# A change to a kernel

A Trainium2 kernel in Tile for eight cores. Each change is traced through the code before it is run; then its result is given, and at the end why.

## The reference

~~~python
import numpy as np
import jax
import jax.numpy as jnp
def _softmax(x, axis=-1):
    return jax.nn.softmax(x, axis=axis)
def _gelu(x):
    return jax.nn.gelu(x, approximate=True)
def _silu(x):
    return jax.nn.silu(x)
def _sigmoid(x):
    return jax.nn.sigmoid(x)
def _layernorm(x, axis=-1, eps=1e-5):
    m = jnp.mean(x, axis=axis, keepdims=True)
    v = jnp.var(x, axis=axis, keepdims=True)
    return (x - m) / jnp.sqrt(v + eps)
def _scatter_add(tgt, idx, src, axis=0):
    return tgt.at[idx].add(src)
def _segment_sum(src, seg, n):
    return jax.ops.segment_sum(src, seg, n)
kernel_name = 'mk_adj_ffn_d1_adj_512_6ccd2b'
def setup_float32(seed: int = 0):
    np.random.seed(seed)
    _w = jnp.asarray
    def _rec_inputs():
        import jax
        import jax.numpy as jnp
        _gk = jax.random.key(0)
        x = -0.0002928 + 1 * jax.random.normal(jax.random.fold_in(_gk, 1), (3327, 512), jnp.float32)
        _a = jax.random.bernoulli(jax.random.fold_in(_gk, 2), 0.00480914, (3327, 3327))
        _a = jnp.logical_or(_a, jnp.swapaxes(_a, -1, -2))
        _a = jnp.logical_or(_a, jnp.eye(3327, dtype=bool))
        _af = _a.astype(jnp.float32)
        _af = _af * jax.random.uniform(jax.random.fold_in(_gk, 3), (3327, 3327), jnp.float32, 0.05, 1)
        adj = _af
        return x, adj
    x, adj = _rec_inputs()
    def _L0_gnn_setup():
        import jax, jax.numpy as jnp
        import numpy as np
        N = 8192
        IN_C = 512
        OUT_C = 512
        key = jax.random.key(0)
        k1, k2, k3 = jax.random.split(key, 3)
        x = jax.random.normal(k1, (N, IN_C), dtype=jnp.float32)
        adj = jax.random.uniform(k2, (N, N), dtype=jnp.float32)
        w = jax.random.uniform(k3, (IN_C, OUT_C), dtype=jnp.float32)
        return {'x': x, 'adj': adj, 'w': w}
    _L0_gnn_all = _L0_gnn_setup()
    _L0_gnn_in = {k: v for k, v in _L0_gnn_all.items() if k in ('w', )}
    del _L0_gnn_all
    def _L0_ffn_setup():
        import jax, jax.numpy as jnp
        import numpy as np
        E = 8
        TOP_K = 2
        D = 512
        H = 1024
        B, S = (16, 4096)
        key = jax.random.key(0)
        ks = jax.random.split(key, 10)
        sd = lambda fan_in: 1.0 / np.sqrt(fan_in)
        x = jax.random.normal(ks[0], (B, S, D), dtype=jnp.float32)
        gw1 = jax.random.uniform(ks[1], (D, D // 2), jnp.float32, -sd(D), sd(D))
        gb1 = jnp.zeros((D // 2,), jnp.float32)
        gw2 = jax.random.uniform(ks[2], (D // 2, E), jnp.float32, -sd(D // 2), sd(D // 2))
        gb2 = jnp.zeros((E,), jnp.float32)
        we1 = jax.random.uniform(ks[3], (E, D, H), jnp.float32, -sd(D), sd(D))
        be1 = jnp.zeros((E, H), jnp.float32)
        we2 = jax.random.uniform(ks[4], (E, H, D), jnp.float32, -sd(H), sd(H))
        be2 = jnp.zeros((E, D), jnp.float32)
        return {'x': x, 'gw1': gw1, 'gb1': gb1, 'gw2': gw2, 'gb2': gb2, 'we1': we1, 'be1': be1, 'we2': we2, 'be2': be2}
    _L0_ffn_all = _L0_ffn_setup()
    _L0_ffn_in = {k: v for k, v in _L0_ffn_all.items() if k in ('gw1', 'gb1', 'gw2', 'gb2', 'we1', 'be1', 'we2', 'be2', )}
    del _L0_ffn_all
    return {
        "x": x,
        "adj": adj,
        "L0_gnn_w": _L0_gnn_in["w"],
        "L0_ffn_gw1": _L0_ffn_in["gw1"],
        "L0_ffn_gb1": _L0_ffn_in["gb1"],
        "L0_ffn_gw2": _L0_ffn_in["gw2"],
        "L0_ffn_gb2": _L0_ffn_in["gb2"],
        "L0_ffn_we1": _L0_ffn_in["we1"],
        "L0_ffn_be1": _L0_ffn_in["be1"],
        "L0_ffn_we2": _L0_ffn_in["we2"],
        "L0_ffn_be2": _L0_ffn_in["be2"],
    }
def reference_float32(x, adj, L0_gnn_w, L0_ffn_gw1, L0_ffn_gb1, L0_ffn_gw2, L0_ffn_gb2, L0_ffn_we1, L0_ffn_be1, L0_ffn_we2, L0_ffn_be2):
    import jax
    import jax.numpy as jnp
    def _L0_gnn_ref(x, adj, w):
        import jax, jax.numpy as jnp
        import numpy as np
        N = 8192
        IN_C = 512
        OUT_C = 512
        A = adj + jnp.eye(adj.shape[0], dtype=adj.dtype)
        deg = jnp.sum(A, axis=1)
        d_inv_sqrt = jax.lax.rsqrt(deg)
        A_hat = A * d_inv_sqrt[:, None] * d_inv_sqrt[None, :]
        mm_1 = A_hat @ x
        return jax.nn.elu(mm_1 @ w)
    def _L0_ffn_ref(x, gw1, gb1, gw2, gb2, we1, be1, we2, be2):
        import jax, jax.numpy as jnp
        import numpy as np
        E = 8
        TOP_K = 2
        D = 512
        H = 1024
        B, S = (16, 4096)
        b, s, d = x.shape
        xf = x.reshape(-1, d)
        T = xf.shape[0]
        gate_logits = jax.nn.relu(xf @ gw1 + gb1) @ gw2 + gb2
        gate_weights = jax.nn.softmax(gate_logits, axis=-1)
        top_w, top_idx = jax.lax.top_k(gate_weights, TOP_K)
        top_w = jax.nn.softmax(top_w, axis=-1)
        combine = jnp.zeros((T, E), dtype=xf.dtype)
        combine = combine.at[jnp.arange(T)[:, None], top_idx].add(top_w)
        out = jnp.zeros_like(xf)
        for e in range(E):
            h = jax.nn.gelu(xf @ we1[e] + be1[e], approximate=False)
            y = h @ we2[e] + be2[e]
            out = out + combine[:, e:e + 1] * y
        return out.reshape(b, s, d)
    x = x + _L0_gnn_ref(_layernorm(x, axis=-1), adj, L0_gnn_w)
    x = x + _L0_ffn_ref((_layernorm(x, axis=-1))[None], L0_ffn_gw1, L0_ffn_gb1, L0_ffn_gw2, L0_ffn_gb2, L0_ffn_we1, L0_ffn_be1, L0_ffn_we2, L0_ffn_be2)[0]
    return x
_drawn_inputs = setup_float32
def setup_float32(seed=0):
    import zlib
    import numpy as np
    out = dict(_drawn_inputs(seed))
    spreads = {'L0_ffn_gb1': (0.0, 0.1),
     'L0_ffn_gb2': (0.0, 0.1),
     'L0_ffn_be1': (0.0, 0.468),
     'L0_ffn_be2': (0.0, 0.1)}
    factors = {}
    for name, (base, spread) in spreads.items():
        noise = np.random.default_rng([zlib.crc32(name.encode()), seed]).standard_normal(out[name].shape)
        drawn = base * np.exp(spread * noise) if base else spread * noise
        out[name] = jnp.asarray(drawn.astype(out[name].dtype))
    for name, factor in factors.items():
        out[name] = (out[name] * factor).astype(out[name].dtype)
    return out
def setup_inputs():
    return {k: jnp.asarray(v).astype(jnp.bfloat16) for k, v in setup_float32(0).items()}
def reference(**inputs):
    out = reference_float32(**{k: v.astype(jnp.float32) for k, v in inputs.items()})
    return jax.tree.map(lambda v: v.astype(jnp.bfloat16), out)
~~~

## The kernel

This version passes the check below. Parts that the changes do not touch are left out, as marked.

~~~python
import concourse.bass as bass
import concourse.tile as tile
from concourse import mybir
from concourse.libnrt import PhysicalAddress, get_dma_mask_from_physical, logical_to_physical_core_id
BF = mybir.dt.bfloat16
F32 = mybir.dt.float32
U32 = mybir.dt.uint32
I32 = mybir.dt.int32
AF = mybir.ActivationFunctionType
OP = mybir.AluOpType
AX = mybir.AxisListType
ET = mybir.EngineType
N = 3327
D = 512
T = 416
P4 = 104
NC26 = 26
E = 8
H = 1024
NS = 208
NMIN = 56
WARM0 = 0
G8 = [list(range(8))]
ORDER = list(range(8))
def input_shard_spec():
    return {}
def kernel(tc, ins, outs):
# ... lines 28 to 36 left out
    with ExitStack() as st:
        st.enter_context(tc.manual_schedule(engines={ET.SP, ET.PE, ET.DVE, ET.Activation, ET.Pool}))
        cst = st.enter_context(tc.sbuf_pool(name="cst", bufs=1))
        wpool = st.enter_context(tc.sbuf_pool(name="wpool", bufs=1))
        pk = st.enter_context(tc.sbuf_pool(name="pk", bufs=1))
        psp = st.enter_context(tc.psum_pool(name="psp", bufs=1))
        PS = psp.tile([128, 8, 512], F32, name="PS")
        def B(b, p, n):
            return PS[0:p, b, 0:n]
        def Bh(b, p, n):
            return PS[0:p, b, :].bitcast(BF)[:, 0:n]
        W01 = wpool.tile([128, 2, 8192], BF, name="W01")
        We = {0: W01[:, 0, :], 1: W01[:, 1, :]}
        for e in range(2, 8):
            We[e] = wpool.tile([128, 8192], BF, name=f"We{e}")[:]
        W1 = {e: We[e][:, 0:4096].rearrange("p (c n) -> p c n", c=4) for e in range(E)}
        W2 = {e: We[e][:, 4096:8192].rearrange("p (c n) -> p c n", c=8) for e in range(E)}
        A = [We[4 + k // 2][0:P4, (k % 2) * 4096:(k % 2) * 4096 + N + 1] for k in range(4)]
        def xt(c, p0=0, p1=128):
            return We[6 + c // 13][p0:p1, (c % 13) * 512:(c % 13) * 512 + 512]
        ph = ExitStack()
        pa = ph.enter_context(tc.sbuf_pool(name="pa", bufs=1))
        tmp = ph.enter_context(tc.sbuf_pool(name="tmp", bufs=2))
        nc.scalar.preload_act_table_set("natural_log_exp_and_others")
        adjv = adj[bass.ds(base, T), :].rearrange("(p k) c -> p k c", k=4)
        xo = pk.tile([P4, 4, D], BF, name="xo")
# ... lines 63 to 69 left out
        brow = pa.tile([66, 128], BF, name="brow")
# ... lines 71 to 75 left out
        ones = cst.tile([128, 128], BF, name="ones")
        nc.vector.memset(ones[:], 1.0)
        ident = cst.tile([128, 128], BF, name="ident")
        nc.gpsimd.affine_select(out=ident[:], in_=ones[:], pattern=[[-1, 128]], base=0,
                                channel_multiplier=1, compare_op=OP.is_equal, fill=0.0)
        one1 = cst.tile([128, 1], F32, name="one1")
        nc.vector.memset(one1[:], 1.0)
        eps1 = cst.tile([128, 1], F32, name="eps1")
        nc.vector.memset(eps1[:], 1e-5)
        nhalf = cst.tile([128, 1], F32, name="nhalf")
        nc.gpsimd.memset(nhalf[:], -0.5)
        zw = cst.tile([128, 512], BF, name="zw")
# ... lines 88 to 90 left out
        hks = pk.tile([128, 4, 4 * NS + P4], BF, name="hks")
        nc.vector.memset(hks[:, :, 4 * NS:4 * NS + P4], 0.0)
        onef = pa.tile([P4, 128], F32, name="onef")
        nc.vector.memset(onef[:], 1.0)
        nc.scalar.dma_start(out=We[7][127:128, 0:12 * 512], in_=xl[:, 13 * 512:25 * 512])
        def loadx(c0, c1):
            w0 = (c0 % 13) * 512
            nc.sync.dma_start(out=We[6 + c0 // 13][0:127, w0:w0 + (c1 - c0) * 512], in_=xv[:, c0 * 512:c1 * 512])
# ... lines 99 to 101 left out
        g2 = pa.tile([128, 2, 8], BF, name="g2")
        nc.scalar.dma_start(out=g2[:], in_=gw2[:, :].rearrange("(c p) n -> p c n", p=128))
        b2row = pa.tile([1, 8], BF, name="b2row")
        nc.scalar.dma_start(out=b2row[:], in_=gb2[:].rearrange("(o n) -> o n", o=1))
        be2s = pk.tile([8, D], BF, name="be2s")
        nc.scalar.dma_start(out=be2s[:], in_=be2[:, :])
        wg = pa.tile([128, 4, D], BF, name="wg")
        g1 = pa.tile([128, 4, 256], BF, name="g1")
        sel = cst.tile([128, 2], F32, name="sel")
        nc.gpsimd.iota(sel[:], pattern=[[1, 2]], base=0, channel_multiplier=0, allow_small_or_imprecise_dtypes=True)
        tt = cst.tile([P4, 4], F32, name="tt")
        nc.gpsimd.iota(tt[:], pattern=[[1, 4]], base=0, channel_multiplier=4, allow_small_or_imprecise_dtypes=True)
        i17 = cst.tile([P4, 17], F32, name="i17")
        nc.gpsimd.iota(i17[:], pattern=[[26, 17]], base=0, channel_multiplier=0, allow_small_or_imprecise_dtypes=True)
        i26 = cst.tile([P4, 26], F32, name="i26")
        nc.gpsimd.iota(i26[:], pattern=[[1, 26]], base=0, channel_multiplier=0, allow_small_or_imprecise_dtypes=True)
        iota8 = cst.tile([P4, 8], F32, name="iota8")
        nc.gpsimd.iota(iota8[:], pattern=[[1, 8]], base=0, channel_multiplier=0, allow_small_or_imprecise_dtypes=True)
        tri = cst.tile([128, 128], BF, name="tri")
        nc.gpsimd.affine_select(out=tri[:], in_=ones[:], pattern=[[1, 128]], base=0,
                                channel_multiplier=-1, compare_op=OP.is_gt, fill=0.0)
        iotas = cst.tile([128, NS], BF, name="iotas")
        nc.gpsimd.iota(iotas[:], pattern=[[1, NS]], base=0, channel_multiplier=0,
                       allow_small_or_imprecise_dtypes=True)
        shv = cst.tile([128, 1], F32, name="shv")
        nc.vector.tensor_copy(shv[:], sel[:, bass.ds(sh, 1)])
        nc.vector.tensor_scalar(out=tt[:], in0=tt[:], scalar1=shv[0:P4, 0:1], scalar2=None, op0=OP.subtract)
        ge = cst.tile([P4, 4, 17], F32, name="ge")
        Lq = cst.tile([P4, 4, 16], F32, name="Lq")
        qv = cst.tile([P4, 4], F32, name="qv")
        Rc = cst.tile([P4, 4, 26], F32, name="Rc")
# ... lines 133 to 139 left out
        mv = pa.tile([P4, 2, 2], F32, name="mv")
        vr = pa.tile([P4, 4], F32, name="vr")
        nm = pa.tile([P4, 4], F32, name="nm")
        rv = pa.tile([P4, 4], F32, name="rv")
        for k in range(2):
            bs = pa.tile([P4, 6], F32, name=f"bs{k}")
# ... lines 146 to 152 left out
        Rr = pa.tile([P4, 4, 26, 2], F32, name="Rr")
        def rstd():
            nc.vector.tensor_scalar(out=nm[:, 0:2], in0=mv[:, :, 0], scalar1=-1.0, scalar2=None, op0=OP.mult)
            nc.scalar.activation(out=rv[:, 0:2], in_=mv[:, :, 1], func=AF.Ln, bias=eps1[0:P4, :])
            nc.scalar.activation(out=rv[:, 2:4], in_=vr[:, 2:4], func=AF.Ln, bias=eps1[0:P4, :], scale=1.0 / D)
            nc.scalar.activation(out=rv[:], in_=rv[:], func=AF.Exp, scale=-0.5)
        def relay():
            nc.vector.tensor_tensor(out=nm[:], in0=nm[:], in1=rv[:], op=OP.mult)
            for t, v in ((0, rv), (1, nm)):
                nc.vector.tensor_tensor(out=Rr[:, :, :, t], in0=Rc[:],
                                        in1=v[:].rearrange("p (k o) -> p k o", o=1).broadcast_to([P4, 4, 26]), op=OP.mult)
        ATr = pk.tile([128, 10816], BF, name="ATr")
        AT = [ATr[:, h * 5408:(h + 1) * 5408].rearrange("p (c k t) -> p c k t", c=NC26, k=2) for h in range(2)]
        GR = [(k, c0, c1) for k in range(4) for (c0, c1) in ((0, 9), (9, 18), (18, 26))]
        degp = pa.tile([P4, 5], F32, name="degp")
        dv = pk.tile([P4, 4], F32, name="dv")
        so = pa.tile([P4, 4, 2], F32, name="so")
        loc = pa.tile([16, 52], F32, name="loc")
        stj = pa.tile([128, NC26, 2], F32, name="stj")
        dg = tmp.tile([P4, 4, P4], F32, name="dg", tag="ex")
        drow = pa.tile([128, 4, P4], F32, name="drow")
        bT = pk.tile([128, 66], F32, name="bT")
        def ptv(i):
            k, c0, c1 = GR[i]
            return Bh((0, 1, 2, 3, 6, 7)[i % 6], 128, (c1 - c0) * P4).rearrange("p (c t) -> p c t", t=P4)
        def trans(i):
            k, c0, c1 = GR[i]
            Av = A[k].rearrange("p (q c) -> p q c", c=26)
            pt = ptv(i)
            for c in range(c0, c1):
                nc.tensor.transpose(pt[:, c - c0, :], Av[:, :, c], ident[0:P4, 0:P4])
        def evac(i, eng):
            k, c0, c1 = GR[i]
            o = AT[k // 2][:, c0:c1, k % 2, :]
            if eng == "v":
                nc.vector.tensor_copy(o, ptv(i))
            else:
                nc.scalar.copy(o, ptv(i))
        def rowsum(k, a, b, col):
            nc.vector.tensor_scalar(out=We[2][0:P4, a:b], in0=A[k][:, a:b], scalar1=1.0, scalar2=None, op0=OP.mult,
                                    op1=OP.add, accum_out=degp[:, col:col + 1])
        def warm(n, b):
            for _ in range(n):
                nc.tensor.matmul(B(b, 128, 512), lhsT=zero, rhs=zw[:], start=True, stop=True)
        def dsend():
            nc.vector.tensor_tensor(out=degp[:, 3:4], in0=degp[:, 3:4], in1=degp[:, 4:5], op=OP.add)
            nc.scalar.activation(out=dv[:], in_=degp[:, 0:4], func=AF.Ln, bias=one1[0:P4, :])
            nc.scalar.activation(out=dv[:], in_=dv[:], func=AF.Exp, scale=-0.5)
            nc.vector.tensor_tensor(out=Rr[:], in0=Rr[:],
                                    in1=dv[:].rearrange("p (k a b) -> p k a b", a=1, b=1).broadcast_to([P4, 4, 26, 2]),
                                    op=OP.mult)
            pq = B(5, 16, 52)
            for k in range(4):
                nc.tensor.matmul(pq, lhsT=Lq[:, k, :], rhs=Rr[:, k].rearrange("p a b -> p (a b)"),
                                 start=(k == 0), stop=(k == 3))
            nc.vector.tensor_copy(loc[:], pq)
        rowsum(0, 0, N + 1, 0)
        for i in range(3):
            trans(i)
            evac(i, "s")
        rowsum(1, 0, N + 1, 1)
        rstd()
        for i in range(3, 6):
            trans(i)
            evac(i, "s")
        rowsum(2, 0, N + 1, 2)
        relay()
        for i in range(6, 8):
            trans(i)
            evac(i, "s")
        trans(8)
        rowsum(3, 0, 1664, 3)
        rowsum(3, 1664, N + 1, 4)
        trans(9)
        trans(10)
        dsend()
        trans(11)
        evac(8, "v")
        nc.vector.memset(xt(13, 0, 1)[:, 0:2], 0.0)
        loadx(13, 17)
        loadx(17, 22)
        loadx(22, 26)
        nc.sync.dma_start(out=wg[:], in_=gw[:, :].rearrange("(c p) n -> p c n", p=128))
        nc.sync.dma_start(out=g1[:], in_=gw1[:, :].rearrange("(c p) n -> p c n", p=128))
        evac(9, "s")
        evac(10, "v")
        evac(11, "s")
        pb = Bh(4, 128, 66)
        nc.tensor.transpose(pb, brow[:], ident[0:66, 0:66])
        nc.scalar.copy(bT[:], pb)
        nc.vector.tensor_tensor(out=so[:, :, 0], in0=dv[:], in1=rv[:], op=OP.mult)
        nc.vector.tensor_tensor(out=so[:, :, 1], in0=dv[:], in1=nm[:], op=OP.mult)
        for k in range(4):
            nc.vector.tensor_scalar(out=dg[:, k, :], in0=ident[0:P4, 0:P4], scalar1=dv[:, k:k + 1], scalar2=None,
                                    op0=OP.mult)
        warm(WARM0, 4)
        stf = stj[:].rearrange("p a b -> p (a b)")
        with tc.collective(replica_groups=G8, shared_outs=[stf], sems=1) as cc:
            (recv,) = cc.sems
            inc = cc.remote_dma_broadcast_einops(stf, loc[:], remote_sem=recv, repeat="R q f -> S (R q) f")
            cc.wait_inc(recv, inc, acquire=[stf])
        def loadw(e):
            nc.sync.dma_start(out=W1[e], in_=we1[e, :, :].rearrange("(c p) n -> p c n", p=128))
            nc.sync.dma_start(out=W2[e], in_=we2[e, :, :].rearrange("(c p) n -> p c n", p=128))
        for e in range(6):
            loadw(e)
        xso = [We[6 + k // 3][0:P4, 6656 + (k % 3) * 512:6656 + (k % 3) * 512 + 512] for k in range(4)]
        for k in range(4):
            nc.gpsimd.tensor_scalar(out=xso[k], in0=xo[:, k, :], scalar1=so[:, k, 0:1],
                                    scalar2=so[:, k, 1:2], op0=OP.mult, op1=OP.add)
        for c in range(NC26):
            if c % 4 == 3:
                nc.scalar.activation(out=xt(c), in_=xt(c), func=AF.Identity,
                                     bias=stj[:, c, 1:2], scale=stj[:, c, 0:1])
            else:
                nc.vector.tensor_scalar(out=xt(c), in0=xt(c), scalar1=stj[:, c, 0:1],
                                        scalar2=stj[:, c, 1:2], op0=OP.mult, op1=OP.add)
        x1 = pk.tile([P4, 4, D], F32, name="x1")
        CT = pk.tile([P4, 4, 2, P4], BF, name="CT")
        Ck = pk.tile([P4, 4, NS], BF, name="Ck")
        C2 = pk.tile([P4, NS], BF, name="C2")
        cbf = pk.tile([P4, 4, 8], BF, name="cbf")
        wv = pk.tile([P4, 2, 4], F32, name="wv")
        s12 = pk.tile([P4, 2, 4], F32, name="s12")
        rows = [pk.tile([1, 32], I32, name=f"row{h}") for h in range(2)]
        mT = pa.tile([128, 4, T], BF, name="mT")
        hk = pa.tile([P4, 4, D], BF, name="hk")
        hT = pa.tile([128, 4, 4, P4], BF, name="hT")
        mx = pa.tile([P4, 4, 8], F32, name="mx")
        mi = pa.tile([P4, 4, 8], U32, name="mi")
        mif = pa.tile([P4, 4, 2], F32, name="mif")
        m1 = pa.tile([P4, 4, 8], BF, name="m1")
        gt = pa.tile([P4, 4, 8], BF, name="gt")
        cats = [pa.tile([P4, 4, 8], BF, name=f"cat{h}") for h in range(2)]
        MMo = pa.tile([P4, 2, 8], BF, name="MMo")
        sl = pa.tile([P4, 8], F32, name="sl")
        Gk = pa.tile([P4, 4, NS], BF, name="Gk")
        gT1 = pa.tile([128, 4, 2, P4], BF, name="gT1")
        bs2 = pa.tile([P4, 4, 6], F32, name="bs2")
        mvk = pa.tile([P4, 4, 2], F32, name="mvk")
        r2 = pa.tile([P4, 4], F32, name="r2")
        exs = {}
        def MM(k):
            return cats[k // 2][:, 3, :] if k % 2 == 0 else MMo[:, k // 2, :]
        def mTe(k):
            h = k // 2
            b = 4 - 4 * h
            nc.vector.tensor_tensor(out=mT[:, :, k * P4:(k + 1) * P4], in0=PS[:, b:b + 4, (k % 2) * P4:(k % 2 + 1) * P4],
                                    in1=drow[:, k:k + 1, :].broadcast_to([128, 4, P4]), op=OP.mult)
        def mmx(k):
            for dc in range(4):
                nc.tensor.matmul(B(4 + k % 2, P4, D), lhsT=mT[:, dc, k * P4:(k + 1) * P4], rhs=wg[:, dc, :],
                                 start=(dc == 0), stop=(dc == 3))
        def exA(k):
            exs[k] = tmp.tile([P4, D], F32, name="ex")
            nc.scalar.activation(out=exs[k][:], in_=B(4 + k % 2, P4, D), func=AF.Exp)
        def elV(k):
            nc.vector.scalar_tensor_tensor(out=x1[:, k, :], in0=B(4 + k % 2, P4, D), scalar=0.0, in1=xo[:, k, :],
                                           op0=OP.max, op1=OP.add)
            nc.vector.scalar_tensor_tensor(out=x1[:, k, :], in0=exs[k][:], scalar=1.0, in1=x1[:, k, :],
                                           op0=OP.min, op1=OP.add)
            nc.vector.bn_stats(out=bs2[:, k, :], in_=x1[:, k, :])
            nc.vector.bn_aggr(out=mvk[:, k, :], in_=bs2[:, k, :])
        def rsA(k):
            nc.scalar.activation(out=r2[:, k:k + 1], in_=mvk[:, k, 1:2], func=AF.Ln, bias=eps1[0:P4, :])
            nc.scalar.activation(out=r2[:, k:k + 1], in_=r2[:, k:k + 1], func=AF.Exp, scale=-0.5)
        def rsP(k):
            nc.vector.tensor_scalar(out=r2[:, k:k + 1], in0=mvk[:, k, 1:2], scalar1=1e-5, scalar2=None, op0=OP.add)
            nc.gpsimd.tensor_tensor(out=r2[:, k:k + 1], in0=r2[:, k:k + 1], in1=nhalf[0:P4, :], op=OP.pow)
        def hV(k):
            nc.vector.tensor_scalar(out=hk[:, k, :], in0=x1[:, k, :], scalar1=mvk[:, k, 0:1], scalar2=r2[:, k:k + 1],
                                    op0=OP.subtract, op1=OP.mult)
        def trh(k):
            pt = Bh(6 + k % 2, 128, 4 * P4).rearrange("p (c t) -> p c t", c=4)
            for dc in range(4):
                nc.tensor.transpose(pt[:, dc, :], hk[:, k, dc * 128:(dc + 1) * 128], ident[0:P4, 0:P4])
            nc.scalar.copy(hT[:, k], pt)
        def gate(k):
            pg = B(4 + k % 2, 128, 2 * P4).rearrange("p (c t) -> p c t", c=2)
            for hc in range(2):
                for dc in range(4):
                    nc.tensor.matmul(pg[:, hc, :], lhsT=g1[:, dc, hc * 128:(hc + 1) * 128], rhs=hT[:, k, dc, :],
                                     start=(dc == 0), stop=(dc == 3))
            nc.scalar.activation(out=gT1[:, k, 0, :], in_=pg[:, 0, :], func=AF.Relu, bias=bT[:, 64:65])
            nc.vector.tensor_scalar(out=gT1[:, k, 1, :], in0=pg[:, 1, :], scalar1=bT[:, 65:66], scalar2=0.0,
                                    op0=OP.add, op1=OP.max)
        def logit(k):
            lg = B(6 + k % 2, P4, 8)
            for hc in range(2):
                nc.tensor.matmul(lg, lhsT=gT1[:, k, hc, :], rhs=g2[:, hc, :], start=(hc == 0), stop=False)
            nc.tensor.matmul(lg, lhsT=ones[0:1, 0:P4], rhs=b2row[:], start=False, stop=True)
            nc.vector.max(out=mx[:, k, :], in_=lg)
            nc.vector.max_index(out=mi[:, k, :], in_max=mx[:, k, :], in_values=lg)
            nc.vector.tensor_copy(mif[:, k, :], mi[:, k, 0:2])
            i1, i2 = mif[:, k, 0:1], mif[:, k, 1:2]
            nc.vector.tensor_scalar(out=m1[:, k, :], in0=iota8[:], scalar1=i1, scalar2=None, op0=OP.is_equal)
            nc.vector.tensor_scalar(out=gt[:, k, :], in0=iota8[:], scalar1=i1, scalar2=None, op0=OP.is_gt)
            nc.vector.scalar_tensor_tensor(out=MM(k), in0=iota8[:], scalar=i2, in1=m1[:, k, :],
                                           op0=OP.is_equal, op1=OP.add)
            nc.vector.scalar_tensor_tensor(out=cats[k // 2][:, 1 + k % 2, :], in0=iota8[:], scalar=i2, in1=gt[:, k, :],
                                           op0=OP.is_gt, op1=OP.add)
            if k % 2:
                nc.vector.tensor_tensor(out=cats[k // 2][:, 0, :], in0=cats[k // 2][:, 3, :], in1=MM(k), op=OP.add)
        def rowT(h):
            prow = B(6, 1, 40)[:, 8:40]
            nc.tensor.matmul(prow, lhsT=ones[0:P4, 0:1], rhs=cats[h][:].rearrange("p a b -> p (a b)"),
                             start=True, stop=True)
            nc.vector.tensor_scalar(out=rows[h][:, 0:8], in0=prow[:, 0:8], scalar1=float(NMIN), scalar2=None, op0=OP.max)
            nc.vector.tensor_copy(rows[h][:, 8:32], prow[:, 8:32])
        def slots(k):
            slot = B(6 + k % 2, P4, 8)
            nc.tensor.matmul(slot, lhsT=tri[0:P4, 0:P4], rhs=MM(k), start=True, stop=False)
            nc.tensor.matmul(slot, lhsT=ones[0:P4, 0:P4], rhs=cats[k // 2][:, 1 + k % 2, :], start=False, stop=True)
            for j in range(2):
                nc.vector.scalar_tensor_tensor(out=sl[:], in0=iota8[:], scalar=mif[:, k, j:j + 1], in1=slot,
                                               op0=OP.is_equal, op1=OP.mult, accum_out=s12[:, j, k:k + 1])
            nc.vector.tensor_scalar(out=Gk[:, k, :], in0=iotas[0:P4, :], scalar1=s12[:, 0, k:k + 1],
                                    scalar2=None, op0=OP.is_equal)
            nc.vector.scalar_tensor_tensor(out=Gk[:, k, :], in0=iotas[0:P4, :], scalar=s12[:, 1, k:k + 1],
                                           in1=Gk[:, k, :], op0=OP.is_equal, op1=OP.add)
        def sortk(k):
            for g in range(2):
                pgk = B((4 if k % 2 == 0 else 6) + g, 128, 2 * NS).rearrange("p (c t) -> p c t", c=2)
                for i in range(2):
                    dc = 2 * g + i
                    nc.tensor.matmul(pgk[:, i, :], lhsT=hk[:, k, dc * 128:(dc + 1) * 128], rhs=Gk[:, k, :],
                                     start=True, stop=True)
                if g == 0:
                    nc.scalar.copy(hks[:, 0:2, k * NS:(k + 1) * NS], pgk)
                else:
                    nc.vector.tensor_copy(hks[:, 2:4, k * NS:(k + 1) * NS], pgk)
        why = "two k groups of 104 tokens, 208 slots each"
        regs = {}
        def ldregs(h):
            def ld(eng, a, b, mx_):
                return nc.values_load_multi_w_load_instructions(rows[h][:, a:b], engines=[eng], min_val=0, max_val=mx_,
                                                                skip_runtime_bounds_check_because=why)[1]
            regs[ET.PE, h] = ld(ET.PE, 0, 8, NS)
            regs[ET.Activation, h] = ld(ET.Activation, 0, 8, NS)
            for e0 in (0, 4):
                nc.tensor.move_shape([nc.tensor.shape_register(h * 8 + e) for e in range(e0, e0 + 4)],
                                     [[(1, regs[ET.PE, h][e])] for e in range(e0, e0 + 4)])
                nc.scalar.move_shape([nc.scalar.shape_register(h * 8 + e) for e in range(e0, e0 + 4)],
                                     [[(1, regs[ET.Activation, h][e])] for e in range(e0, e0 + 4)])
            for eng in (ET.Pool, ET.DVE):
                v = ld(eng, 8, 32, NS)
                for e in range(E):
                    for k in (0, 1):
                        regs[eng, "off", 2 * h + k, e] = 0 if e == 0 else v[8 * k + e]
                    regs[eng, "pos", 2 * h, e] = 0
                    regs[eng, "pos", 2 * h + 1, e] = nc.s_assert_within(v[16 + e], 0, P4,
                                                                        skip_runtime_bounds_check_because=why)
        def seg(eng, what, k, e):
            v = regs[eng, what, k, e]
            return slice(0, P4) if isinstance(v, int) else bass.ds(v, P4)
        hTe = [ATr[:, i * 832:(i + 1) * 832].rearrange("p (c t) -> p c t", c=4) for i in range(3)]
        gTb = [ATr[:, o:o + 1664].rearrange("p (c t) -> p c t", c=8) for o in (2496, 5408)]
        yk = [ATr[:, o:o + 1248].rearrange("p (c t) -> p c t", c=4) for o in (4160, 7072, 8320, 9568)]
        UNITS = [(0, 0), (0, 1), (0, 2), (1, 0), (1, 1), (1, 2), (0, 3), (1, 3), (0, 4), (1, 4), (0, 5), (1, 5),
                 (0, 6), (0, 7), (1, 6), (1, 7)]
        pfn = [0]
        def pyv(u):
            b = 2 if (u < 3 or u % 2) else 6
            return PS[:, b:b + 2, 0:2 * NS].rearrange("p b (c t) -> p b c t", c=2)
        def gather(u):
            h, e = UNITS[u]
            for k in (2 * h, 2 * h + 1):
                nc.gpsimd.tensor_copy(hTe[u % 3][:, :, seg(ET.Pool, "pos", k, e)],
                                      hks[:, :, k * NS:k * NS + NS + P4][:, :, seg(ET.Pool, "off", k, e)])
        def F(u, a=0, b=8):
            h, e = UNITS[u]
            te, se = nc.tensor.shape_register(h * 8 + e), nc.scalar.shape_register(h * 8 + e)
            for hc in range(a, b):
                i = pfn[0] % 4
                pfn[0] += 1
                pf = PS[:, i // 2, (i % 2) * NS:(i % 2 + 1) * NS]
                for dc in range(4):
                    nc.tensor.matmul(pf.shape_from_register(te), lhsT=W1[e][:, dc, hc * 128:(hc + 1) * 128],
                                     rhs=hTe[u % 3][:, dc, :].shape_from_register(te),
                                     start=(dc == 0), stop=(dc == 3))
                nc.scalar.activation(out=gTb[u % 2][:, hc, :].shape_from_register(se),
                                     in_=pf.shape_from_register(se),
                                     func=AF.Gelu, bias=bT[:, e * 8 + hc:e * 8 + hc + 1])
        def S(u, a=0, b=4):
            h, e = UNITS[u]
            te = nc.tensor.shape_register(h * 8 + e)
            py = pyv(u)
            for dc in range(a, b):
                for hc in range(8):
                    nc.tensor.matmul(py[:, dc // 2, dc % 2, :].shape_from_register(te),
                                     lhsT=W2[e][:, hc, dc * 128:(dc + 1) * 128],
                                     rhs=gTb[u % 2][:, hc, :].shape_from_register(te),
                                     start=(hc == 0), stop=(hc == 7))
            if b == 4:
                for k in (2 * h, 2 * h + 1):
                    nc.vector.tensor_copy(yk[k].rearrange("p (b c) t -> p b c t", c=2)[:, :, :, seg(ET.DVE, "off", k, e)],
                                          py[:, :, :, seg(ET.DVE, "pos", k, e)])
        def pyzero(u):
            for dc in range(4):
                nc.tensor.matmul(pyv(u)[:, dc // 2, dc % 2, :], lhsT=zero, rhs=zw[:, 0:NS], start=True, stop=True)
        for h in range(2):
            b0 = 4 - 4 * h
            hooks = {}
            if h == 0:
                def dro():
                    pdr = B(0, 128, 4 * P4)
                    nc.tensor.matmul(pdr, lhsT=onef[:], rhs=dg[:].rearrange("p a b -> p (a b)"), start=True, stop=True)
                    nc.scalar.copy(drow[:].rearrange("p a b -> p (a b)"), pdr)
                hooks = {10: dro}
            else:
                mTe(0)
                mTe(1)
                hooks = {2: lambda: (mmx(0), exA(0), elV(0), rsA(0)),
                         4: lambda: (mmx(1), exA(1), hV(0), elV(1), rsA(1)),
                         10: lambda: (trh(0), hV(1)), 12: lambda: gate(0), 14: lambda: logit(0), 15: lambda: trh(1),
                         16: lambda: (slots(0), gate(1)), 18: lambda: (logit(1), sortk(0)), 20: lambda: rowT(0),
                         21: lambda: slots(1), 24: lambda: sortk(1)}
            for c in range(NC26):
                for dc in range(4):
                    nc.tensor.matmul(PS[:, b0 + dc, 0:NS], lhsT=xt(c)[:, dc * 128:(dc + 1) * 128],
                                     rhs=AT[h][:, c].rearrange("p a b -> p (a b)"),
                                     start=(c == 0), stop=(c == NC26 - 1))
                if c == NC26 - 2:
                    for dc in range(4):
                        for k in range(2):
                            nc.tensor.matmul(PS[:, b0 + dc, k * P4:(k + 1) * P4],
                                             lhsT=xso[2 * h + k][:, dc * 128:(dc + 1) * 128],
                                             rhs=ident[0:P4, 0:P4], start=False, stop=False,
                                             skip_group_check=True)
                if c in hooks:
                    hooks[c]()
        loadw(6)
        loadw(7)
        mTe(2)
        mTe(3)
        ldregs(0)
        gather(0)
        gather(1)
        mmx(2)
        exA(2)
        elV(2)
        rsP(2)
        mmx(3)
        exA(3)
        nc.scalar.preload_act_table(AF.Gelu)
        pyzero(0)
        F(0, 0, 4)
        elV_split = nc.vector.scalar_tensor_tensor(out=x1[:, 3, :], in0=B(5, P4, D), scalar=0.0, in1=xo[:, 3, :],
                                                   op0=OP.max, op1=OP.add)
        hV(2)
        nc.vector.scalar_tensor_tensor(out=x1[:, 3, :], in0=exs[3][:], scalar=1.0, in1=x1[:, 3, :],
                                       op0=OP.min, op1=OP.add)
# ... lines 505 to 532 left out
        th = pa.tile([P4, 4, 8], F32, name="th")
        ex8 = pa.tile([P4, 4, 8], F32, name="ex8")
        ssum = pa.tile([P4, 4], F32, name="ssum")
        dp = pa.tile([P4, 4], F32, name="dp")
        cm = pa.tile([P4, 8], F32, name="cm")
        def weights():
            nc.vector.tensor_tensor(out=ex8[:], in0=mx[:], in1=mx[:, :, 0:1].broadcast_to([P4, 4, 8]), op=OP.subtract)
            nc.scalar.activation(out=th[:], in_=ex8[:], func=AF.Tanh, scale=0.5)
            nc.vector.tensor_scalar(out=ex8[:], in0=th[:], scalar1=-1.0, scalar2=1.0, op0=OP.mult, op1=OP.add)
            nc.vector.reciprocal(out=ex8[:], in_=ex8[:])
            nc.vector.scalar_tensor_tensor(out=ex8[:], in0=th[:], scalar=1.0, in1=ex8[:], op0=OP.add, op1=OP.mult)
            nc.vector.tensor_reduce(out=ssum[:], in_=ex8[:], axis=AX.X, op=OP.add)
            nc.vector.reciprocal(out=ssum[:], in_=ssum[:])
            nc.vector.scalar_tensor_tensor(out=dp[:], in0=ex8[:, :, 1], scalar=-1.0, in1=ssum[:], op0=OP.add, op1=OP.mult)
            nc.scalar.activation(out=dp[:], in_=dp[:], func=AF.Tanh, scale=-0.5)
            nc.vector.tensor_scalar(out=wv[:, 0, :], in0=dp[:], scalar1=0.5, scalar2=0.5, op0=OP.mult, op1=OP.add)
            nc.vector.tensor_scalar(out=wv[:, 1, :], in0=dp[:], scalar1=-0.5, scalar2=0.5, op0=OP.mult, op1=OP.add)
        def cbuild(k):
            nc.vector.tensor_scalar(out=Ck[:, k, :], in0=iotas[0:P4, :], scalar1=s12[:, 0, k:k + 1],
                                    scalar2=wv[:, 0, k:k + 1], op0=OP.is_equal, op1=OP.mult)
            nc.vector.tensor_scalar(out=C2[:], in0=iotas[0:P4, :], scalar1=s12[:, 1, k:k + 1],
                                    scalar2=wv[:, 1, k:k + 1], op0=OP.is_equal, op1=OP.mult)
            nc.vector.tensor_tensor(out=Ck[:, k, :], in0=Ck[:, k, :], in1=C2[:], op=OP.add)
            nc.vector.tensor_scalar(out=cm[:], in0=iota8[:], scalar1=mif[:, k, 0:1], scalar2=wv[:, 0, k:k + 1],
                                    op0=OP.is_equal, op1=OP.mult)
            nc.vector.tensor_scalar(out=cbf[:, k, :], in0=iota8[:], scalar1=mif[:, k, 1:2], scalar2=wv[:, 1, k:k + 1],
                                    op0=OP.is_equal, op1=OP.mult)
            nc.vector.tensor_tensor(out=cbf[:, k, :], in0=cbf[:, k, :], in1=cm[:], op=OP.add)
        weights()
        for k in range(4):
            cbuild(k)
        ph.close()
        pcs = st.enter_context(tc.sbuf_pool(name="pcs", bufs=2))
        pc1 = st.enter_context(tc.sbuf_pool(name="pc1", bufs=1))
        cT = pc1.tile([8, 4, P4], BF, name="cT")
        ob = pc1.tile([P4, 4, D], BF, name="ob")
        def consts():
            pct = Bh(4, P4, 8 * P4).rearrange("p (k s t) -> p k s t", k=4, s=2)
            for k in range(4):
                for s in range(2):
                    nc.tensor.transpose(pct[:, k, s, :], Ck[:, k, s * P4:(s + 1) * P4], ident[0:P4, 0:P4])
            nc.scalar.copy(CT[:], pct)
            pc = Bh(5, 8, 4 * P4).rearrange("p (k t) -> p k t", k=4)
            for k in range(4):
                nc.tensor.transpose(pc[:, k, :], cbf[:, k, :], ident[0:P4, 0:P4])
            nc.scalar.copy(cT[:], pc)
        def addb(k):
            pe = B(4 + k % 2, P4, D)
            nc.tensor.matmul(pe, lhsT=cT[:, k, :], rhs=be2s[:], start=True, stop=True)
            nc.vector.scalar_tensor_tensor(out=x1[:, k, :], in0=pe, scalar=-1.0, in1=x1[:, k, :],
                                           op0=OP.add, op1=OP.add)
        yrs = {}
        def back(k):
            pt2 = Bh(4 + k % 2, P4, 2 * D).rearrange("p (s d) -> p s d", s=2)
            yrs[k] = pcs.tile([P4, 2, D], BF, name="yr")
            for s in range(2):
                for dc in range(4):
                    nc.tensor.transpose(pt2[:, s, dc * 128:(dc + 1) * 128], yk[k][:, dc, s * P4:(s + 1) * P4], ident[:])
            nc.scalar.copy(yrs[k][:, 0, :], pt2[:, 0, :])
            nc.vector.tensor_copy(yrs[k][:, 1, :], pt2[:, 1, :])
        def comb(k, b):
            po = B(b, P4, D)
            for s in range(2):
                nc.tensor.matmul(po, lhsT=CT[:, k, s, :], rhs=yrs[k][:, s, :], start=(s == 0), stop=(s == 1))
            nc.vector.tensor_tensor(out=ob[:, k, :], in0=po, in1=x1[:, k, :], op=OP.add)
        extra = {4: lambda: consts(), 5: lambda: (addb(0), addb(1)), 6: lambda: (addb(2), addb(3))}
        for u in range(3, 16):
            if u + 2 < 16:
                gather(u + 2)
            F(u)
            S(u - 1)
            if u in extra:
                extra[u]()
            if u == 14:
                back(0)
                back(1)
                gather_done = True
            if u == 15:
                comb(0, 4)
                comb(1, 5)
        S(15)
        back(2)
        back(3)
        comb(2, 4)
        comb(3, 5)
        land = W01[0:P4, :, :].rearrange("p a b -> p (a b)")
        with tc.collective(replica_groups=G8, shared_outs=[W01[:]], sems=4) as cc:
            for arm in tc.SwitchCoreId([ET.Pool], n=256):
                if arm.logical % 8 == 0:
                    cc.wait_entry_barrier(synchronizes=[W01[:]])
# ... lines 623 to 644 left out
~~~

## The check

Each version is built for the chip and then run in the instruction-level simulator with its race detector on. The run must end, and the outputs must be finite and agree with the reference within bounds. A version can fail by a data race, a semaphore race, a deadlock, NaN or inf, wrong values, a read of memory that it has not written, or a refusal by the build. The simulator fills memory that was never written with NaN and refuses most reads of bytes that still belong to an earlier tile. Tile gives a tile its slot at its first write; tiles of one tag take their slots in the order in which the code first writes them, while other ready work may be reordered; a deadlock over slots is found when the kernel is built. The race detector takes semaphore waits and drains, with what follows from them, as order. Queue order serves between TensorE's matmuls and transposes, except in the row-tile case below; on another engine it does not order a compute instruction's write after an earlier compute instruction's read, whatever the distance. It also counts as data races, when nothing orders them, two engines on one PSUM bank and 32-partition quadrant, reads included; two matmuls from different row tiles of one tiling mode into one bank and quadrant; and two Pool instructions in which different Q7 cores both read or both write the same 16 partitions, the cores being counted from each operand's start partition. A wait on an engine's compute instruction covers its earlier compute instructions. Most reads of SBUF or PSUM bytes last written under another tensor's name are refused, padding included.

## Change 1, to the kernel above

~~~diff
--- before.py
+++ after.py
@@ -40,11 +40,13 @@
         wpool = st.enter_context(tc.sbuf_pool(name="wpool", bufs=1))
         pk = st.enter_context(tc.sbuf_pool(name="pk", bufs=1))
         psp = st.enter_context(tc.psum_pool(name="psp", bufs=1))
-        PS = psp.tile([128, 8, 512], F32, name="PS")
+        pf = [psp.tile([128, 512], F32, name=f"pf{i}") for i in range(4)]
+        pyt = [psp.tile([128, 2, 512], F32, name=f"py{i}") for i in range(2)]
+        BK = [pf[0][:], pf[1][:], pyt[0][:, 0, :], pyt[0][:, 1, :], pf[2][:], pf[3][:], pyt[1][:, 0, :], pyt[1][:, 1, :]]
         def B(b, p, n):
-            return PS[0:p, b, 0:n]
+            return BK[b][0:p, 0:n]
         def Bh(b, p, n):
-            return PS[0:p, b, :].bitcast(BF)[:, 0:n]
+            return BK[b][0:p, :].bitcast(BF)[:, 0:n]
         W01 = wpool.tile([128, 2, 8192], BF, name="W01")
         We = {0: W01[:, 0, :], 1: W01[:, 1, :]}
         for e in range(2, 8):
@@ -161,8 +163,9 @@
             for t, v in ((0, rv), (1, nm)):
                 nc.vector.tensor_tensor(out=Rr[:, :, :, t], in0=Rc[:],
                                         in1=v[:].rearrange("p (k o) -> p k o", o=1).broadcast_to([P4, 4, 26]), op=OP.mult)
-        ATr = pk.tile([128, 10816], BF, name="ATr")
-        AT = [ATr[:, h * 5408:(h + 1) * 5408].rearrange("p (c k t) -> p c k t", c=NC26, k=2) for h in range(2)]
+        atc = ExitStack()
+        atp = atc.enter_context(tc.sbuf_pool(name="atp", bufs=1, side="right"))
+        AT = [atp.tile([128, NC26, 2, P4], BF, name=f"AT{h}")[:] for h in range(2)]
         GR = [(k, c0, c1) for k in range(4) for (c0, c1) in ((0, 9), (9, 18), (18, 26))]
         degp = pa.tile([P4, 5], F32, name="degp")
         dv = pk.tile([P4, 4], F32, name="dv")
@@ -174,7 +177,7 @@
         bT = pk.tile([128, 66], F32, name="bT")
         def ptv(i):
             k, c0, c1 = GR[i]
-            return Bh((0, 1, 2, 3, 6, 7)[i % 6], 128, (c1 - c0) * P4).rearrange("p (c t) -> p c t", t=P4)
+            return Bh((0, 1, 2, 3, 6, 7, 0, 1, 2, 3, 0, 1)[i], 128, (c1 - c0) * P4).rearrange("p (c t) -> p c t", t=P4)
         def trans(i):
             k, c0, c1 = GR[i]
             Av = A[k].rearrange("p (q c) -> p q c", c=26)
@@ -217,31 +220,26 @@
             evac(i, "s")
         rowsum(2, 0, N + 1, 2)
         relay()
-        for i in range(6, 8):
+        for i in range(6, 10):
             trans(i)
-            evac(i, "s")
-        trans(8)
         rowsum(3, 0, 1664, 3)
         rowsum(3, 1664, N + 1, 4)
-        trans(9)
-        trans(10)
         dsend()
-        trans(11)
-        evac(8, "v")
+        evac(6, "v")
         nc.vector.memset(xt(13, 0, 1)[:, 0:2], 0.0)
         loadx(13, 17)
         loadx(17, 22)
         loadx(22, 26)
         nc.sync.dma_start(out=wg[:], in_=gw[:, :].rearrange("(c p) n -> p c n", p=128))
         nc.sync.dma_start(out=g1[:], in_=gw1[:, :].rearrange("(c p) n -> p c n", p=128))
-        evac(9, "s")
-        evac(10, "v")
-        evac(11, "s")
         pb = Bh(4, 128, 66)
         nc.tensor.transpose(pb, brow[:], ident[0:66, 0:66])
         nc.scalar.copy(bT[:], pb)
         nc.vector.tensor_tensor(out=so[:, :, 0], in0=dv[:], in1=rv[:], op=OP.mult)
         nc.vector.tensor_tensor(out=so[:, :, 1], in0=dv[:], in1=nm[:], op=OP.mult)
+        evac(7, "s")
+        evac(8, "s")
+        evac(9, "s")
         for k in range(4):
             nc.vector.tensor_scalar(out=dg[:, k, :], in0=ident[0:P4, 0:P4], scalar1=dv[:, k:k + 1], scalar2=None,
                                     op0=OP.mult)
@@ -254,7 +252,7 @@
         def loadw(e):
             nc.sync.dma_start(out=W1[e], in_=we1[e, :, :].rearrange("(c p) n -> p c n", p=128))
             nc.sync.dma_start(out=W2[e], in_=we2[e, :, :].rearrange("(c p) n -> p c n", p=128))
-        for e in range(6):
+        for e in range(4):
             loadw(e)
         xso = [We[6 + k // 3][0:P4, 6656 + (k % 3) * 512:6656 + (k % 3) * 512 + 512] for k in range(4)]
         for k in range(4):
@@ -296,9 +294,10 @@
             return cats[k // 2][:, 3, :] if k % 2 == 0 else MMo[:, k // 2, :]
         def mTe(k):
             h = k // 2
-            b = 4 - 4 * h
-            nc.vector.tensor_tensor(out=mT[:, :, k * P4:(k + 1) * P4], in0=PS[:, b:b + 4, (k % 2) * P4:(k % 2 + 1) * P4],
-                                    in1=drow[:, k:k + 1, :].broadcast_to([128, 4, P4]), op=OP.mult)
+            for dc in range(4):
+                nc.vector.tensor_tensor(out=mT[:, dc, k * P4:(k + 1) * P4],
+                                        in0=BK[4 - 4 * h + dc][:, (k % 2) * P4:(k % 2 + 1) * P4],
+                                        in1=drow[:, k, :], op=OP.mult)
         def mmx(k):
             for dc in range(4):
                 nc.tensor.matmul(B(4 + k % 2, P4, D), lhsT=mT[:, dc, k * P4:(k + 1) * P4], rhs=wg[:, dc, :],
@@ -405,15 +404,14 @@
         def seg(eng, what, k, e):
             v = regs[eng, what, k, e]
             return slice(0, P4) if isinstance(v, int) else bass.ds(v, P4)
-        hTe = [ATr[:, i * 832:(i + 1) * 832].rearrange("p (c t) -> p c t", c=4) for i in range(3)]
-        gTb = [ATr[:, o:o + 1664].rearrange("p (c t) -> p c t", c=8) for o in (2496, 5408)]
-        yk = [ATr[:, o:o + 1248].rearrange("p (c t) -> p c t", c=4) for o in (4160, 7072, 8320, 9568)]
         UNITS = [(0, 0), (0, 1), (0, 2), (1, 0), (1, 1), (1, 2), (0, 3), (1, 3), (0, 4), (1, 4), (0, 5), (1, 5),
                  (0, 6), (0, 7), (1, 6), (1, 7)]
         pfn = [0]
+        def nb(u):
+            pfn[0] += 1
+            return BK[(0, 1)[pfn[0] % 2] if u < 3 else (0, 1, 4, 5)[pfn[0] % 4]]
         def pyv(u):
-            b = 2 if (u < 3 or u % 2) else 6
-            return PS[:, b:b + 2, 0:2 * NS].rearrange("p b (c t) -> p b c t", c=2)
+            return pyt[0 if (u < 3 or u % 2) else 1][:, :, 0:2 * NS].rearrange("p b (c t) -> p b c t", c=2)
         def gather(u):
             h, e = UNITS[u]
             for k in (2 * h, 2 * h + 1):
@@ -423,9 +421,7 @@
             h, e = UNITS[u]
             te, se = nc.tensor.shape_register(h * 8 + e), nc.scalar.shape_register(h * 8 + e)
             for hc in range(a, b):
-                i = pfn[0] % 4
-                pfn[0] += 1
-                pf = PS[:, i // 2, (i % 2) * NS:(i % 2 + 1) * NS]
+                pf = nb(u)[:, 0:NS]
                 for dc in range(4):
                     nc.tensor.matmul(pf.shape_from_register(te), lhsT=W1[e][:, dc, hc * 128:(hc + 1) * 128],
                                      rhs=hTe[u % 3][:, dc, :].shape_from_register(te),
@@ -445,7 +441,7 @@
                                      start=(hc == 0), stop=(hc == 7))
             if b == 4:
                 for k in (2 * h, 2 * h + 1):
-                    nc.vector.tensor_copy(yk[k].rearrange("p (b c) t -> p b c t", c=2)[:, :, :, seg(ET.DVE, "off", k, e)],
+                    nc.vector.tensor_copy(yk[k][:].rearrange("p (b c) t -> p b c t", c=2)[:, :, :, seg(ET.DVE, "off", k, e)],
                                           py[:, :, :, seg(ET.DVE, "pos", k, e)])
         def pyzero(u):
             for dc in range(4):
@@ -458,41 +454,48 @@
                     pdr = B(0, 128, 4 * P4)
                     nc.tensor.matmul(pdr, lhsT=onef[:], rhs=dg[:].rearrange("p a b -> p (a b)"), start=True, stop=True)
                     nc.scalar.copy(drow[:].rearrange("p a b -> p (a b)"), pdr)
-                hooks = {10: dro}
+                hooks = {3: lambda: (trans(10), trans(11), evac(10, "s"), evac(11, "s"), loadw(4), loadw(5)),
+                         10: dro}
             else:
                 mTe(0)
                 mTe(1)
                 hooks = {2: lambda: (mmx(0), exA(0), elV(0), rsA(0)),
-                         4: lambda: (mmx(1), exA(1), hV(0), elV(1), rsA(1)),
-                         10: lambda: (trh(0), hV(1)), 12: lambda: gate(0), 14: lambda: logit(0), 15: lambda: trh(1),
-                         16: lambda: (slots(0), gate(1)), 18: lambda: (logit(1), sortk(0)), 20: lambda: rowT(0),
-                         21: lambda: slots(1), 24: lambda: sortk(1)}
+                         4: lambda: (mmx(1), exA(1), hV(0), elV(1)),
+                         11: lambda: (trh(0), rsA(1), hV(1)), 13: lambda: gate(0), 15: lambda: (logit(0), trh(1)),
+                         17: lambda: (gate(1), slots(0)), 20: lambda: (logit(1), sortk(0)), 23: lambda: rowT(0),
+                         24: lambda: slots(1)}
             for c in range(NC26):
                 for dc in range(4):
-                    nc.tensor.matmul(PS[:, b0 + dc, 0:NS], lhsT=xt(c)[:, dc * 128:(dc + 1) * 128],
+                    nc.tensor.matmul(BK[b0 + dc][:, 0:NS], lhsT=xt(c)[:, dc * 128:(dc + 1) * 128],
                                      rhs=AT[h][:, c].rearrange("p a b -> p (a b)"),
                                      start=(c == 0), stop=(c == NC26 - 1))
                 if c == NC26 - 2:
                     for dc in range(4):
                         for k in range(2):
-                            nc.tensor.matmul(PS[:, b0 + dc, k * P4:(k + 1) * P4],
+                            nc.tensor.matmul(BK[b0 + dc][:, k * P4:(k + 1) * P4],
                                              lhsT=xso[2 * h + k][:, dc * 128:(dc + 1) * 128],
                                              rhs=ident[0:P4, 0:P4], start=False, stop=False,
                                              skip_group_check=True)
                 if c in hooks:
                     hooks[c]()
+        atc.close()
+        mp_ = st.enter_context(tc.sbuf_pool(name="moe", bufs=1, side="right", reuse_waits="tile"))
+        hTe = [mp_.tile([128, 4, NS], BF, name=f"hTe{i}") for i in range(3)]
+        gTb = [mp_.tile([128, 8, NS], BF, name=f"gTb{i}") for i in range(2)]
+        yk = [mp_.tile([128, 4, NS + P4], BF, name=f"yk{i}") for i in range(4)]
         loadw(6)
         loadw(7)
         mTe(2)
         mTe(3)
         ldregs(0)
-        gather(0)
-        gather(1)
         mmx(2)
         exA(2)
         elV(2)
         rsP(2)
         mmx(3)
+        sortk(1)
+        gather(0)
+        gather(1)
         exA(3)
         nc.scalar.preload_act_table(AF.Gelu)
         pyzero(0)
@@ -558,44 +561,40 @@
             nc.vector.tensor_scalar(out=cbf[:, k, :], in0=iota8[:], scalar1=mif[:, k, 1:2], scalar2=wv[:, 1, k:k + 1],
                                     op0=OP.is_equal, op1=OP.mult)
             nc.vector.tensor_tensor(out=cbf[:, k, :], in0=cbf[:, k, :], in1=cm[:], op=OP.add)
-        weights()
-        for k in range(4):
-            cbuild(k)
-        ph.close()
-        pcs = st.enter_context(tc.sbuf_pool(name="pcs", bufs=2))
-        pc1 = st.enter_context(tc.sbuf_pool(name="pc1", bufs=1))
-        cT = pc1.tile([8, 4, P4], BF, name="cT")
-        ob = pc1.tile([P4, 4, D], BF, name="ob")
+        cT = pk.tile([8, 4, P4], BF, name="cT")
+        def nbh(p, n):
+            return nb(5)[0:p, :].bitcast(BF)[:, 0:n]
         def consts():
-            pct = Bh(4, P4, 8 * P4).rearrange("p (k s t) -> p k s t", k=4, s=2)
+            pct = nbh(P4, 8 * P4).rearrange("p (k s t) -> p k s t", k=4, s=2)
             for k in range(4):
                 for s in range(2):
                     nc.tensor.transpose(pct[:, k, s, :], Ck[:, k, s * P4:(s + 1) * P4], ident[0:P4, 0:P4])
             nc.scalar.copy(CT[:], pct)
-            pc = Bh(5, 8, 4 * P4).rearrange("p (k t) -> p k t", k=4)
+            pc = nbh(8, 4 * P4).rearrange("p (k t) -> p k t", k=4)
             for k in range(4):
                 nc.tensor.transpose(pc[:, k, :], cbf[:, k, :], ident[0:P4, 0:P4])
             nc.scalar.copy(cT[:], pc)
         def addb(k):
-            pe = B(4 + k % 2, P4, D)
+            pe = nb(5)[0:P4, :]
             nc.tensor.matmul(pe, lhsT=cT[:, k, :], rhs=be2s[:], start=True, stop=True)
             nc.vector.scalar_tensor_tensor(out=x1[:, k, :], in0=pe, scalar=-1.0, in1=x1[:, k, :],
                                            op0=OP.add, op1=OP.add)
         yrs = {}
         def back(k):
-            pt2 = Bh(4 + k % 2, P4, 2 * D).rearrange("p (s d) -> p s d", s=2)
+            pt2 = nbh(P4, 2 * D).rearrange("p (s d) -> p s d", s=2)
             yrs[k] = pcs.tile([P4, 2, D], BF, name="yr")
             for s in range(2):
                 for dc in range(4):
                     nc.tensor.transpose(pt2[:, s, dc * 128:(dc + 1) * 128], yk[k][:, dc, s * P4:(s + 1) * P4], ident[:])
             nc.scalar.copy(yrs[k][:, 0, :], pt2[:, 0, :])
             nc.vector.tensor_copy(yrs[k][:, 1, :], pt2[:, 1, :])
-        def comb(k, b):
-            po = B(b, P4, D)
+        def comb(k):
+            po = nb(5)[0:P4, :]
             for s in range(2):
                 nc.tensor.matmul(po, lhsT=CT[:, k, s, :], rhs=yrs[k][:, s, :], start=(s == 0), stop=(s == 1))
             nc.vector.tensor_tensor(out=ob[:, k, :], in0=po, in1=x1[:, k, :], op=OP.add)
-        extra = {4: lambda: consts(), 5: lambda: (addb(0), addb(1)), 6: lambda: (addb(2), addb(3))}
+        extra = {3: weights, 4: lambda: cbuild(0), 5: lambda: cbuild(1), 6: lambda: cbuild(2), 7: lambda: cbuild(3),
+                 8: consts, 9: lambda: (addb(0), addb(1)), 10: lambda: (addb(2), addb(3))}
         for u in range(3, 16):
             if u + 2 < 16:
                 gather(u + 2)
@@ -603,18 +602,22 @@
             S(u - 1)
             if u in extra:
                 extra[u]()
+            if u == 7:
+                ph.close()
+                pcs = st.enter_context(tc.sbuf_pool(name="pcs", bufs=2))
+                pc1 = st.enter_context(tc.sbuf_pool(name="pc1", bufs=1))
+                ob = pc1.tile([P4, 4, D], BF, name="ob")
             if u == 14:
                 back(0)
                 back(1)
-                gather_done = True
             if u == 15:
-                comb(0, 4)
-                comb(1, 5)
+                comb(0)
+                comb(1)
         S(15)
         back(2)
         back(3)
-        comb(2, 4)
-        comb(3, 5)
+        comb(2)
+        comb(3)
         land = W01[0:P4, :, :].rearrange("p a b -> p (a b)")
         with tc.collective(replica_groups=G8, shared_outs=[W01[:]], sems=4) as cc:
             for arm in tc.SwitchCoreId([ET.Pool], n=256):
~~~

### Trace

**1. The hunks in order.**
- PSUM: one `PS` tile becomes `pf[0..3]` (one bank each) and `pyt[0..1]` (two banks each). `BK` maps 0,1→pf0,pf1; 2,3→py0; 4,5→pf2,pf3; 6,7→py1.
- `ATr` is replaced by two `AT` tiles in right-side pool `atp`.
- `ptv` takes an explicit bank list. Transposes 6..9 are issued before `dsend`, their evacuations later, and 10, 11 move into hook 3 of h=0.
- `loadw(4)` and `loadw(5)` move into the same hook.
- `mTe` becomes four DVE instructions.
- `hTe`, `gTb`, `yk` become tiles of pool `moe` after `atc.close()`. `nb(u)` picks F's bank, and `pyv` uses `pyt`.
- Hooks of h=1 are shifted. `sortk(1)`, `gather(0)` and `gather(1)` come after `mmx(3)`.
- `weights`, `cbuild`, `consts`, `addb` move into the u loop. `cT` moves to `pk`, and `ph.close()` to the end of u=7.

**2. PSUM capacity.** 4×1 + 2×2 = 8 banks of 2 KiB. `[128, 2, 512]` F32 is 4096 B, two banks, and each `BK` entry lies in one bank. It fits exactly.

**3. Transposes.** Banks for i = 0..11 are 0,1,2,3,6,7,0,1,2,3,0,1. Could `trans(6)`..`trans(9)` overwrite something unread? They reuse banks 0..3 of i = 0..3, whose `evac(i, "s")` are issued before them. Bank 0 goes on to `trans(10)`, after `evac(6, "v")`, and bank 1 to `trans(11)`, after `evac(7, "s")`. Each is a tracked read-before-write on one tile.

PE issues trans 6..9, then the bank 5 matmuls of `dsend`. These need `Rr` from DVE and `dv` from ACT. ACT's work before `dv` is evac 0..5 and `rstd`, none of which waits on a later PE instruction. DVE's `evac(6)` follows the `loc` copy. No cycle arises.

**4. Late trans(10), trans(11).** They belong to k=3, so they write `AT[1]`, first read in the h=1 loop. The h=0 loop reads only `AT[0]`, filled by i = 0..5. The h=0 accumulators are banks 4..7, while the transposes use 0 and 1, so no open group is disturbed. `dro` at c=10 writes bank 0 after `evac(10, "s")`.

**5. Is A[3] still intact there?** `A[3]` lies in `We[5]`. The early loop is now `for e in range(4)`, and `loadw(4), loadw(5)` stand after both transposes and their evacuations. The We[4]/We[5] overwrite therefore follows every reader in trace order, and the dependency is on the We tiles. `loadw(2)` overwrites the row-sum scratch as it did. This closes.

**6. mTe.** `BK[4 - 4*h + dc][:, (k%2)*P4 : ...]` gives banks 4..7 for h=0 and 0..3 for h=1, columns 0:104 or 104:208. These are the accumulated columns. Shapes are [128, 104] on all three operands, with one PSUM input on VectorE. Legal.

**7. Hooks of h=1.** Accumulators are 0..3 and hooks use 4..7.
- c=2, 4: `mmx` in banks 4, 5.
- c=11: `trh(0)` in bank 6 reads `hk[:, 0]` from `hV(0)` at c=4; `rsA(1)` precedes `hV(1)`.
- c=13: `gate(0)` in bank 4. c=15: `logit(0)` in 6, `trh(1)` in 7.
- c=17: `gate(1)` in 5; `slots(0)` needs `MM(0)` and `cats[0][:, 1]`, both written by `logit(0)`.
- c=20: `logit(1)` in 7, then `sortk(0)` in 4, 5 using `Gk[:, 0]`.
- c=23: `rowT(0)` needs all of `cats[0]`, complete after `logit(1)`.
- c=24: `slots(1)`. All hook keys are below 26, so each runs.

`sortk(1)` uses banks 6, 7 after `mmx(3)` and writes `hks` columns 208:416. `gather(0)` and `gather(1)` follow it. For e=1, the offset is expert 0's count, at most 104, so k=1 reads at most up to 208+104+104 = 416. No column of the unwritten k=2 block is touched.

**8. Does ldregs(0) wait on something later?** It needs `rows[0]`, written on DVE by `rowT(0)` at c=23. PE's load stands before `sortk(1)`, and DVE's rowT writes stand before `mTe(2)`. Pool then runs `rsP(2)` before `gather(0)`, and `elV(2)` does not depend on gather. No cycle.

**9. The reused right side.** AT is 2×5408×2 = 21632 B. moe is 3×1664 + 2×3328 + 4×2496 = 4992 + 6656 + 9984 = 21632 B. The tiles overlay AT, so which reads could meet AT's old bytes?
- `hTe`: k even writes 0:104, k odd writes pos:pos+104. The F width is max(56, total), and 56 lies within the first write, so all read columns are written.
- `gTb`: ACT writes the same count that PE reads, both loaded from `rows[h][:, 0:8]`.
- `yk`: `back` reads 0:208. Writes cover off:off+104 for ascending e, adjacent offsets differ by at most 104, and off[7]+104 ≥ 208. Complete, with largest column 312.

The overlay needs a wait on the AT readers. The pool is opened after `atc.close()` with `reuse_waits="tile"`; Tile generates the semaphores for slot reuse.

**10. F and S banks.** For u<3, `nb` alternates banks 1, 0, 1, 0, and S uses py0 (2, 3). Banks 4..7 stay free for the k=2, 3 work, part of which is left out. From u=3, F cycles 0, 1, 4, 5, odd S uses py0 and even S py1. S copies fixed 104 columns, so columns past the register count must be finite. `pyzero(0)` fills both banks of py0 over 2×208, and py1 was filled over 2×208 by `sortk(1)` under the same tile. Banks 0, 1 are read only over the register shape. Closed.

**11. Tail banks.** `consts`, `addb`, `back`, `comb` take `nb(5)`, that is 0, 1, 4, 5. Widths: `2 * D` BF is 2048 B and 8×104 BF is 1664 B, each within one bank. ACT and DVE both read `pt2` in `back`; Tile serializes same-bank pairs of two engines within a tensor.

**12. Pool lifetime.** `weights` runs at u=3, `cbuild(0..3)` at u=4..7, and `ph.close()` after `cbuild(3)`. From u=8, `consts` and `addb` read `Ck`, `cbf`, `cT`, `be2s`, `x1`, `CT`, all in `pk`; gathers use `hks`, also `pk`. `ob` and `pcs` are bound at u=7, before `back(0)` at u=14. `yr` has two slots: back 0, back 1, comb 0, comb 1, back 2, back 3, so each reuse follows its reader. S(13), unit (0,7), precedes `back(0)`.

**13. Space.** The phase with `pa` alive grows by `cT`, 4×104×2 = 832 B. With lines left out no total is made, so this remains a small risk.

**14. Weighing.** No fault was met. The riskiest new access is `moe` over AT's bytes, closed by `atc.close()` before the pool and by the write coverage in step 9. What remains is the unseen lines and the 832 B. The forecast is a pass.

Verdict before the run: it passes the check (chance of passing: 79 in 100).

### Result

The version passed the check.

## Why change 1 passed

A near version gave wrong values:

~~~text
AssertionError: relative error 2.849976e-01 > 2e-2
assert 0.28499763287480523 < 0.02
~~~

From that version to this one:

~~~diff
--- before.py
+++ after.py
@@ -253,5 +253,5 @@
             nc.sync.dma_start(out=W1[e], in_=we1[e, :, :].rearrange("(c p) n -> p c n", p=128))
             nc.sync.dma_start(out=W2[e], in_=we2[e, :, :].rearrange("(c p) n -> p c n", p=128))
-        for e in range(6):
+        for e in range(4):
             loadw(e)
         xso = [We[6 + k // 3][0:P4, 6656 + (k % 3) * 512:6656 + (k % 3) * 512 + 512] for k in range(4)]
@@ -455,5 +455,6 @@
                     nc.tensor.matmul(pdr, lhsT=onef[:], rhs=dg[:].rearrange("p a b -> p (a b)"), start=True, stop=True)
                     nc.scalar.copy(drow[:].rearrange("p a b -> p (a b)"), pdr)
-                hooks = {3: lambda: (trans(10), trans(11), evac(10, "s"), evac(11, "s")), 10: dro}
+                hooks = {3: lambda: (trans(10), trans(11), evac(10, "s"), evac(11, "s"), loadw(4), loadw(5)),
+                         10: dro}
             else:
                 mTe(0)
~~~

The likeliest break was the shared storage of adjacency rows and weights. `A[3]` is `We[5][0:P4, 4096:...]`, 3328 columns from 4096, and `W2[5]` is `We[5][:, 4096:8192]`: the same bytes. This change moves `trans(10)` and `trans(11)`, both k=3, into hook 3 of h=0, far below the early weight loads. Two lines keep it right: `for e in range(4):`, and the hook `(trans(10), trans(11), evac(10, "s"), evac(11, "s"), loadw(4), loadw(5))`. The loads come after the last readers in trace order, so the tracked dependency makes them wait.

The near version kept `for e in range(6):`. There `loadw(5)` came before the two transposes. Tile then ordered the transposes after the load, and they read expert weights as adjacency for chunks 9 to 25 of k=3. Those bytes were written, under the tensor's own name and in order, so no race or stale-read report arose; only `relative error 2.849976e-01 > 2e-2` showed it.

The deciding rule is Tile's: it keeps conflicting accesses to one tile in the order the code gives, right or wrong. The alias comes from the code. `W1[5]` covers `A[2]`, whose transposes end with i=8, before the loads; in the near version only `W2[5]` did the harm.

On a chip. No chip run of this version is shown, and a pass in the simulator leaves that open.

The trace in hindsight. The forecast was right. Step 5 decided it: it asked whether `A[3]` in `We[5]` was intact and closed that with `for e in range(4)` and the loads after the moved transposes. The near run confirms that this was the place. No step that the forecast rests on is false, but two details are. Step 1 says that `consts` and `addb` move into the u loop, where they already stood at u=4 to 6 and only move later. Step 12 says that they read `CT`, which `consts` writes and `comb` reads. Step 14 ranked `moe` over AT's bytes as the riskiest access; the near run shows the `We[5]` overwrite was at least as easy to get wrong. Recounted: 21632 B for AT and for moe, columns up to 416 in the first two gathers and 312 in `yk`, 832 B for `cT`. Step 9 rested on the builder's handling of `reuse_waits="tile"`, and steps 10 and 13 partly on left-out lines; the pass settles all three for the simulator.

To carry over. When a read is moved later in a Tile kernel and its buffer is aliased by a later load into the same tile, check that the load moves behind it too: Tile orders conflicting accesses as written, so a load left in front can give finite wrong values with no race report.
